# A change to a kernel

A Trainium2 kernel in raw Bass. Each change is traced through the code before it is run; then its result is given, and at the end why.

## The inputs

From the reference program:

~~~python
kernel_name = 'mk_conv_seq_d4_conv_nhwc384_r4_5c7c70'
~~~

The reference program's inputs, by name, type and shape:

~~~text
x: float32 [8, 16, 16, 96]
L0_conv_w1: float32 [16, 9, 8, 12, 12, 2]
L0_conv_b1: float32 [16, 9, 8, 12, 2]
L0_conv_norm1_w: float32 [96]
L0_conv_norm1_b: float32 [96]
L0_conv_norm2_w: float32 [96]
L0_conv_norm2_b: float32 [96]
L0_conv_mlp_w1: float32 [96, 384]
L0_conv_mlp_b1: float32 [384]
L0_conv_mlp_w2: float32 [384, 96]
L0_conv_mlp_b2: float32 [96]
L1_conv_Wu: float32 [96, 192]
L1_conv_bu: float32 [192]
L1_conv_Wv: float32 [96, 192]
L1_conv_bv: float32 [192]
L1_conv_Wo: float32 [192, 96]
L1_conv_bo: float32 [96]
L1_conv_r1_pw: float32 [1, 128]
L1_conv_r1_pb: float32 [128]
L1_conv_r1_lw: float32 [3, 128, 128]
L1_conv_r1_lb: float32 [3, 128]
L1_conv_r1_ow: float32 [128, 192]
L1_conv_r1_ob: float32 [192]
L1_conv_r2_pw: float32 [1, 128]
L1_conv_r2_pb: float32 [128]
L1_conv_r2_lw: float32 [3, 128, 128]
L1_conv_r2_lb: float32 [3, 128]
L1_conv_r2_ow: float32 [128, 192]
L1_conv_r2_ob: float32 [192]
L2_conv_ln_g: float32 [96]
L2_conv_ln_b: float32 [96]
L2_conv_w_in: float32 [384, 96]
L2_conv_w_out: float32 [96, 192]
L2_conv_f_wih_fw: float32 [288, 192]
L2_conv_f_whh_fw: float32 [288, 96]
L2_conv_f_bih_fw: float32 [288]
L2_conv_f_bhh_fw: float32 [288]
L2_conv_f_wih_rv: float32 [288, 192]
L2_conv_f_whh_rv: float32 [288, 96]
L2_conv_f_bih_rv: float32 [288]
L2_conv_f_bhh_rv: float32 [288]
L2_conv_b_wih_fw: float32 [288, 192]
L2_conv_b_whh_fw: float32 [288, 96]
L2_conv_b_bih_fw: float32 [288]
L2_conv_b_bhh_fw: float32 [288]
L2_conv_b_wih_rv: float32 [288, 192]
L2_conv_b_whh_rv: float32 [288, 96]
L2_conv_b_bih_rv: float32 [288]
L2_conv_b_bhh_rv: float32 [288]
L3_conv_ln_g: float32 [96]
L3_conv_ln_b: float32 [96]
L3_conv_w_in: float32 [384, 96]
L3_conv_w_out: float32 [96, 192]
L3_conv_f_wih_fw: float32 [288, 192]
L3_conv_f_whh_fw: float32 [288, 96]
L3_conv_f_bih_fw: float32 [288]
L3_conv_f_bhh_fw: float32 [288]
L3_conv_f_wih_rv: float32 [288, 192]
L3_conv_f_whh_rv: float32 [288, 96]
L3_conv_f_bih_rv: float32 [288]
L3_conv_f_bhh_rv: float32 [288]
L3_conv_b_wih_fw: float32 [288, 192]
L3_conv_b_whh_fw: float32 [288, 96]
L3_conv_b_bih_fw: float32 [288]
L3_conv_b_bhh_fw: float32 [288]
L3_conv_b_wih_rv: float32 [288, 192]
L3_conv_b_whh_rv: float32 [288, 96]
L3_conv_b_bih_rv: float32 [288]
L3_conv_b_bhh_rv: float32 [288]
~~~

## The kernel

This version passes the check below. Parts that the changes do not touch are left out, as marked.

~~~python
from contextlib import ExitStack
import numpy as np
import concourse.bass as bass
from concourse import mybir
F32 = mybir.dt.float32
F16 = mybir.dt.float16
ALU = mybir.AluOpType
ACT = mybir.ActivationFunctionType
P = 128
BATCH, SIDE, C = 8, 16, 96
SEQ = SIDE * SIDE
TOKENS = BATCH * SEQ
TILES = TOKENS // P
HALVES = SEQ // P
BANK = 512
# ... lines 16 to 20 left out
FQ = FREQS // QUARTERS
COMPLEX = 2 * BLOCK
HIDDEN = 4 * C
CHUNKS = 2
D1 = CHUNKS * C
LAGS = 2 * SIDE - 1
RPE = 128
DEPTH = 3
GRUS = ("f_%s_fw", "b_%s_rv", "f_%s_rv", "b_%s_fw")
GATES = 3
STEPS = 16
CHUNK_COUNT = SEQ // STEPS
RING = 2 * STEPS
GROUPS = 2
AFTER_0 = 0.6
PER = 2 * BATCH
def flat(ap):
    return ap.rearrange("p a b -> p (a b)")
# ... lines 39 to 41 left out
    def __init__(self, nc, ctx, name, stream, out, eps, centred=True):
        sb = lambda n, shape: ctx.enter_context(nc.sbuf_tensor(f"{name}_{n}", shape, F32))
        sem = lambda n: ctx.enter_context(nc.semaphore(f"{name}_{n}"))
        self.stream, self.out, self.eps, self.centred = stream, out, eps, centred
        self.stats = sb("stats", [P, TILES, 6])
        self.moments = sb("moments", [P, TILES, 2])
        self.power = sb("power", [P, TILES])
        self.exponent = sb("exponent", [P, TILES])
        self.guess = sb("guess", [P, TILES])
        self.work = sb("work", [P, TILES])
        self.rstd = sb("rstd", [P, TILES])
        self.chained = sem("chained")
        self.power_ready = sem("power_ready")
        self.guess_ready = sem("guess_ready")
        self.rows_ready = sem("rows_ready")
def norm_vector(e, n):
    count = 0
    def link(ins):
        nonlocal count
        count += 1
        ins.then_inc(n.chained, 1)
        e.wait_ge(n.chained, count)
    e.memset(n.exponent[:], -0.5).then_inc(n.power_ready, 1)
    for i in range(TILES):
        last = e.bn_stats(n.stats[:, i, :], n.stream[:, i, :])
    link(last)
    for i in range(TILES):
        last = e.bn_aggr(n.moments[:, i, :], n.stats[:, i, :])
# ... lines 70 to 82 left out
    for i in range(TILES):
# ... lines 84 to 89 left out
        ins.then_inc(n.rows_ready, 1)
def norm_gpsimd(e, n):
    e.wait_ge(n.power_ready, 2)
    e.tensor_tensor(n.guess[:], n.power[:], n.exponent[:], ALU.pow).then_inc(n.guess_ready, 1)
def transposes(e, n, ident, banks, turned):
# ... lines 95 to 101 stand in the diff
        w_raw = sb("w_raw", [C, FREQS * COMPLEX])
        w_for = [sb("w_for_re", [C, FREQS, 32]), sb("w_for_im", [C, FREQS, 32])]
        bias = sb("bias", [P, FQ * BLOCKS])
        dft = sb("dft", [P, HALVES, 2 * FREQS])
# ... lines 106 to 112 stand in the diff
        by_freq = spread[0:FQ].rearrange("p f n b -> p (f n b)")[:, 0:BATCH * BLOCKS * QUARTERS * COMPLEX]\
            .rearrange("p (b n m) -> p b n m", b=BATCH, n=BLOCKS)
        shift0 = sb("shift0", [C, 1])
        loaded = sem("loaded")
        w_loaded = sem("w_loaded")
        chained = sem("chained")
# ... lines 119 to 127 left out
        turned = sem("turned")
        turn_saved_v = sem("turn_saved_v")
        turn_saved_s = sem("turn_saved_s")
        inverted = sem("inverted")
# ... lines 132 to 141 stand in the diff
                e.dma_start(dft[:], d["dft"]).then_inc(loaded, 16)
                e.dma_start(mask[:], d["mask"]).then_inc(loaded, 16)
# ... lines 144 to 157 stand in the diff
                e.tensor_scalar(shift0[:], affine[:, 1:2], float(SIDE), None, ALU.mult).then_inc(chained, 1)
                e.wait_ge(evacuated, BATCH)
                e.wait_ge(chained, 1)
                e.tensor_scalar(spectrum[:, 0, :], spectrum[:, 0, :], shift0[:], None, ALU.add).then_inc(shifted, 1)
                e.wait_ge(shifted, 1)
                for n in range(0, BLOCKS, 2):
                    e.tensor_scalar(spread[:, :, n, :], spectrum[:], mask[:, n:n + 1], None, ALU.mult)\
# ... lines 165 to 170 stand in the diff
                        ins = e.tensor_tensor(
                            mixed[:, :, f].rearrange("p (n b) -> p n b", b=BATCH),
# ... lines 173 to 178 stand in the diff
                    src = banks[m % 8][0:FQ, :].rearrange("p (b j m) -> p b j m", b=4, j=QUARTERS)[:, :, :, 0:COMPLEX]
                    dst = by_freq[:, b0:b0 + 4, n, :].rearrange("p b (j m) -> p b j m", j=QUARTERS)
                    e.tensor_copy(dst, src).then_inc(turn_saved_v, 1)
# ... lines 182 to 219 left out
            def _(e):
                e.wait_ge(loaded, 48)
                for b in range(BATCH):
# ... lines 223 to 227 left out
                    last.then_inc(transformed, 1)
                e.wait_ge(w_ready, 5)
# ... lines 230 to 235 stand in the diff
                            last = e.matmul(banks[k][32 * j:32 * j + 32, f8 * 64:(f8 + 1) * 64],
                                            w_for[part][:, freq, :], flat(spread[:, 2 * freq + part, :, :]),
# ... lines 238 to 243 stand in the diff
                    if m >= 8:
                        e.wait_ge(turn_saved_v if m % 2 == 0 else turn_saved_s, (m - 8) // 2 + 1)
                    for b in range(4):
                        last = e.transpose(banks[m % 8][0:FQ, b * P:(b + 1) * P], mixed[:, n * BATCH + b0 + b, :], ident[:])
                    last.then_inc(turned, 1)
                e.wait_ge(turn_saved_v, 8)
                e.wait_ge(turn_saved_s, 8)
                for g in range(4):
                    half, pair = g // 2, g % 2
                    out = banks[g][:, 0:4 * C].rearrange("p (b n o) -> p b n o", b=4, n=BLOCKS)
                    for k in range(2 * QUARTERS):
                        j, part = divmod(k, 2)
# ... lines 256 to 262 stand in the diff
        sem = lambda n: ctx.enter_context(nc.semaphore("mlp_" + n))
        KH = HIDDEN // P
        NB = TOKENS // BANK
# ... lines 266 to 269 left out
        loaded, turned, scaled = sem("loaded"), sem("turned"), sem("scaled")
        up, activated, down, added, base = sem("up"), sem("activated"), sem("down"), sem("added"), sem("base")
        norm = Norm(nc, ctx, "mlpn", spatial, rows, 1e-5)
        with nc.Block() as block:
            @block.sync
            def _(e):
                for dst, name in ((w1, "L0_mlp_w1"), (w2, "L0_mlp_w2"), (b1, "L0_mlp_b1"), (b2, "L0_mlp_b2"), (affine, "L0_norm2")):
                    e.dma_start(dst[:], d[name]).then_inc(loaded, 16)
            @block.gpsimd
            def _(e):
                norm_gpsimd(e, norm)
                e.wait_ge(loaded, 80)
                e.tensor_tensor(residual[:], residual[:], b2[:].unsqueeze(1).to_broadcast([P, TILES, C]), ALU.add)\
                    .then_inc(base, 1)
            @block.vector
            def _(e):
                norm_vector(e, norm)
                e.wait_ge(base, 1)
                for k in range(NB):
                    e.wait_ge(down, k + 1)
                    e.tensor_tensor(stream[:, 4 * k:4 * k + 4, :], residual[:, 4 * k:4 * k + 4, :],
                                    banks[6 + k % 2][:, 0:4 * C].rearrange("p (t c) -> p t c", c=C), ALU.add)\
                        .then_inc(added, 1)
# ... lines 293 to 307 left out
            def _(e):
                transposes(e, norm, ident, banks, turned)
                e.wait_ge(scaled, NB)
                for k in range(NB + 1):
# ... lines 312 to 318 left out
                    if k >= 1:
                        q = k - 1
                        e.wait_ge(activated, KH * k)
                        if q >= 2:
                            e.wait_ge(added, q - 1)
                        for t in range(4):
                            for m in range(KH):
                                last = e.matmul(banks[6 + q % 2][:, t * C:(t + 1) * C],
# ... lines 327 to 425 stand in the diff
    n = SIDE - abs(lag)
    to, of = (slice(lag, SIDE), slice(0, n)) if lag >= 0 else (slice(0, n), slice(-lag, SIDE))
    return to, of
def toeplitz(nc, d, stream, ident, coef, weights):
    with ExitStack() as ctx:
        sb = lambda n, shape, dt=F32: ctx.enter_context(nc.sbuf_tensor("l1_" + n, shape, dt))
        sem = lambda n: ctx.enter_context(nc.semaphore("l1_" + n))
        NB = TOKENS // BANK
        NDIAG = 4
        rows = sb("rows", [P, TILES, C])
# ... lines 436 to 439 left out
        acc = sb("acc", [C, CHUNKS, TOKENS])
        diag = sb("diag", [C, NDIAG, C])
        base = sb("base", [P, TILES, C])
        loaded, turned, copied = sem("loaded"), sem("turned"), sem("copied")
        uv_done, v_ready, u_ready = sem("uv_done"), sem("v_ready"), sem("u_ready")
        diag_ready, diag_used, conv_done = sem("diag_ready"), sem("diag_used"), sem("conv_done")
        acc_step, summed, gated, projected, added, based = (sem("acc_step"), sem("summed"), sem("gated"),
                                                            sem("projected"), sem("added"), sem("based"))
        norm = Norm(nc, ctx, "l1n", stream, rows, 1e-6, centred=False)
        splits = [WeightSplit(nc, ctx, w) for w in weights]
        banks = [ctx.enter_context(nc.psum_tensor(f"l1_bank{i}", [P, BANK], F32)) for i in range(8)]
        def bank_of(uv, m, k):
            return 4 + (4 * (2 * uv + m) + k) % 4
        with nc.Block() as block:
            @block.sync
            def _(e):
                for dst, name in ((w_uv, "L1_w_uv"), (b_uv, "L1_b_uv"), (w_o, "L1_w_o"), (b_o, "L1_b_o")):
                    e.dma_start(dst[:], d[name]).then_inc(loaded, 16)
                for split in splits:
                    split.load(e, d)
# ... lines 460 to 476 left out
            def _(e):
                norm_vector(e, norm)
                steps = 0
                for m in range(CHUNKS):
                    e.wait_ge(v_ready, NB * (m + 1))
                    for i, (axis, lag) in enumerate(DVE_LAGS):
# ... lines 483 to 492 left out
                        e.wait_ge(acc_step, steps)
# ... lines 494 to 508 stand in the diff
                    e.tensor_tensor(stream[:, 4 * k:4 * k + 4, :], base[:, 4 * k:4 * k + 4, :],
                                    banks[k][:, 0:4 * C].rearrange("p (t c) -> p t c", c=C), ALU.add)\
                        .then_inc(added, 1)
            @block.scalar
            def _(e):
                for k in range(NB):
                    e.wait_ge(turned, 4 * k + 4)
# ... lines 516 to 529 left out
            def _(e):
# ... lines 531 to 547 left out
                for m in range(CHUNKS):
                    for i, (axis, lag) in enumerate(PE_LAGS):
                        e.wait_ge(diag_ready, m * len(PE_LAGS) + i + 1)
                        to, of = shifted(v, axis, lag)
                        for k in range(NB):
# ... lines 553 to 558 left out
                            last = e.matmul(row(to, dst), diag[:, (m * len(PE_LAGS) + i) % NDIAG, :], row(of, src),
                                            start=(i == 0), stop=(i == len(PE_LAGS) - 1))
# ... lines 561 to 568 stand in the diff
                            last = e.matmul(banks[k][:, t * C:(t + 1) * C], v[:, m, tile * P:(tile + 1) * P], w_o[:, m, :],
                                            start=(m == 0), stop=(m == CHUNKS - 1))
                    last.then_inc(projected, 1)
class GruWeights:
    def __init__(self, nc, ctx, layer):
        n = len(GRUS) * GATES
        self.layer = layer
        self.hidden = ctx.enter_context(nc.sbuf_tensor(f"{layer}_w_hidden", [C + 1, 2, n, P], F16))
        self.input = ctx.enter_context(nc.sbuf_tensor(f"{layer}_w_input", [C + 1, 2, CHUNKS, n, P], F16))
class WeightSplit:
    def __init__(self, nc, ctx, weights):
        n = len(GRUS) * GATES
        layer = weights.layer
        hidden_raw = ctx.enter_context(nc.sbuf_tensor(f"{layer}_w_hidden_raw", [C + 1, n, P], F32))
        input_raw = ctx.enter_context(nc.sbuf_tensor(f"{layer}_w_input_raw", [C + 1, CHUNKS, n, P], F32))
        self.raw = ((hidden_raw, f"{layer}_whh", weights.hidden), (input_raw, f"{layer}_wih", weights.input))
        self.loaded = ctx.enter_context(nc.semaphore(f"{layer}_w_raw_loaded"))
        self.hi_ready = ctx.enter_context(nc.semaphore(f"{layer}_w_hi_ready"))
        self.lo_ready = ctx.enter_context(nc.semaphore(f"{layer}_w_lo_ready"))
    def load(self, e, d):
        for raw, name, _ in self.raw:
            e.dma_start(raw[:], d[name]).then_inc(self.loaded, 16)
    def hi(self, e):
        e.wait_ge(self.loaded, 32)
        for raw, _, parts in self.raw:
            e.activation(parts[:, 0], raw[:], ACT.Copy).then_inc(self.hi_ready, 1)
    def lo(self, e):
        for i, (raw, _, parts) in enumerate(self.raw):
            e.wait_ge(self.hi_ready, i + 1)
            e.tensor_tensor(parts[:, 1], raw[:], parts[:, 0], ALU.subtract).then_inc(self.lo_ready, 1)
def gru_layer(nc, d, layer, stream, ident, weights, out_dram=None):
    with ExitStack() as outer:
        sbo = lambda n, shape, dt=F32: outer.enter_context(nc.sbuf_tensor(f"{layer}_{n}", shape, dt))
        gate = sbo("gate", [C, CHUNKS, TOKENS])
        history = sbo("history", [C, SEQ, GROUPS, PER])
# ... lines 604 to 612 left out
def gru_input(nc, d, layer, stream, ident, forward, backward, gate, w_out, w_loaded):
    with ExitStack() as ctx:
        sb = lambda n, shape, dt=F32: ctx.enter_context(nc.sbuf_tensor(f"{layer}i_{n}", shape, dt))
        sem = lambda n: ctx.enter_context(nc.semaphore(f"{layer}i_{n}"))
        NB = TOKENS // BANK
        TB = BANK // BATCH
        rows = sb("rows", [P, TILES, C])
# ... lines 620 to 622 left out
        loaded, turned, scaled, projected = sem("loaded"), sem("turned"), sem("scaled"), sem("projected")
        hi_ready, lo_ready, gate_ready, filled, reversed_ = (sem("hi_ready"), sem("lo_ready"), sem("gate_ready"),
                                                                    sem("filled"), sem("reversed"))
        norm = Norm(nc, ctx, f"{layer}n", stream, rows, 1e-5)
        banks = [ctx.enter_context(nc.psum_tensor(f"{layer}i_bank{i}", [P, BANK], F32)) for i in range(8)]
# ... lines 628 to 631 left out
            def _(e):
                e.dma_start(w_in[:], d[f"{layer}_w_in"]).then_inc(loaded, 16)
                e.dma_start(affine[:], d[f"{layer}_ln"]).then_inc(loaded, 16)
                e.dma_start(w_out[:], d[f"{layer}_w_out"]).then_inc(w_loaded, 16)
            @block.gpsimd
            def _(e):
                norm_gpsimd(e, norm)
                e.wait_ge(norm.guess_ready, 1)
                for i, x in enumerate((forward, backward)):
                    for part in range(2):
                        e.memset(x[0:C, part, :, SEQ:, :], 0.0).then_inc(filled, 1)
                        e.wait_ge(filled, 4 * i + 2 * part + 1)
                        e.memset(x[C:C + 1, part, 1, :, :], 1.0 - part).then_inc(filled, 1)
                        e.wait_ge(filled, 4 * i + 2 * part + 2)
            @block.vector
            def _(e):
                norm_vector(e, norm)
                for i, (m, k) in enumerate(order[:INNER]):
                    cols = slice(k * TB, (k + 1) * TB)
                    e.wait_ge(hi_ready, i + 1)
                    e.tensor_tensor(forward[0:C, 1, m, cols, :], banks[4 + i % 4][0:C, :].rearrange("p (t b) -> p t b", b=BATCH),
                                    forward[0:C, 0, m, cols, :], ALU.subtract).then_inc(lo_ready, 1)
                e.wait_ge(lo_ready, INNER)
                for part in range(2):
                    for m in range(CHUNKS):
                        e.tensor_copy(backward[0:C, part, m, 0:SEQ, :], forward[0:C, part, m, SEQ - 1::-1, :]).then_inc(reversed_, 1)
# ... lines 658 to 674 left out
            def _(e):
                transposes(e, norm, ident, banks, turned)
                e.wait_ge(loaded, 32)
                e.wait_ge(scaled, NB)
                x_all = flat(xT[:])
                for i, (m, k) in enumerate(order):
                    if i >= 4:
                        done = i - 3
                        e.wait_ge(lo_ready, min(done, INNER))
                        if done > INNER:
                            e.wait_ge(gate_ready, done - INNER)
                    e.matmul(banks[4 + i % 4][0:C, :], w_in[:, m * C:(m + 1) * C], x_all[:, k * BANK:(k + 1) * BANK],
                             start=True, stop=True).then_inc(projected, 1)
def gru_steps(nc, layer, weights, forward, backward, history):
    with ExitStack() as ctx:
        sb = lambda n, shape, dt=F32: ctx.enter_context(nc.sbuf_tensor(f"{layer}s_{n}", shape, dt))
        sem = lambda n: ctx.enter_context(nc.semaphore(f"{layer}s_{n}"))
        pairs = lambda n, shape, dt=F32: [sb(f"{n}{g}", shape, dt) for g in range(GROUPS)]
# ... lines 693 to 714 stand in the diff
                done = 0
                def prepare(ins):
                    nonlocal done
                    done += 1
                    ins.then_inc(prepared, 1)
# ... lines 720 to 766 stand in the diff
                e.wait_ge(prepared, 1)
                e.activation(warm[:], warm[:], ACT.Sigmoid)
                e.wait_ge(prepared, PREPARED)
                with e.Fori(0, TURNS):
                    for q in range(RING):
                        p, s = divmod(q, STEPS)
# ... lines 773 to 786 stand in the diff
                with e.Fori(0, TURNS) as turn:
                    for p in range(2):
                        chunk = turn * 2 + p
# ... lines 790 to 799 stand in the diff
            @block.tensor
            def _(e):
# ... lines 802 to 826 left out
                with e.Fori(0, TURNS) as turn:
                    for q in range(RING):
# ... lines 829 to 833 left out
                        for g in range(GROUPS):
# ... lines 835 to 841 stand in the diff
                            e.wait_ge(hi_ready[g], q + 1)
# ... lines 843 to 846 left out
                            e.wait_ge(lo_ready[g], q + 1)
                            for gate in (2, 0, 1):
# ... lines 849 to 860 stand in the diff
        sem = lambda n: ctx.enter_context(nc.semaphore(f"{layer}o_{n}"))
        NB = TOKENS // BANK
        y = sb("y", [C, CHUNKS, SEQ, BATCH])
        s_tok = sb("s_tok", [C, CHUNKS, BATCH, SEQ])
        summed, silu_done, gated, projected, added, stored = (sem("summed"), sem("silu_done"), sem("gated"),
                                                             sem("projected"), sem("added"), sem("stored"))
        banks = [ctx.enter_context(nc.psum_tensor(f"{layer}o_bank{i}", [P, BANK], F32)) for i in range(NB)]
# ... lines 868 to 887 left out
            def _(e):
                for m in range(CHUNKS):
                    e.wait_ge(summed, m + 1)
                    for h in range(2):
                        part = y[:, m, h * P:(h + 1) * P, :]
                        e.activation(part, part, ACT.Silu).then_inc(silu_done, 1)
            @block.tensor
            def _(e):
                e.wait_ge(w_loaded, 16)
                e.wait_ge(gated, 2 * CHUNKS)
                for k in range(NB):
                    for t in range(4):
                        b, half = divmod(4 * k + t, HALVES)
                        for m in range(CHUNKS):
                            last = e.matmul(banks[k][:, t * C:(t + 1) * C], s_tok[:, m, b, half * P:(half + 1) * P], w_out[:, m, :],
                                            start=(m == 0), stop=(m == CHUNKS - 1))
                    last.then_inc(projected, 1)
            if out_dram is not None:
                @block.sync
                def _(e):
                    for k in range(NB):
                        e.wait_ge(added, k + 1)
                        e.dma_start(out_dram[:, 4 * k:4 * k + 4, :], stream[:, 4 * k:4 * k + 4, :]).then_inc(stored, 16)
                    e.wait_ge(stored, 16 * NB)
def build(nc, d, out):
    with ExitStack() as ctx:
        stream = ctx.enter_context(nc.sbuf_tensor("stream", [P, TILES, C], F32))
        ident = ctx.enter_context(nc.sbuf_tensor("ident", [P, P], F32))
        coef = ctx.enter_context(nc.sbuf_tensor("coef", [C, CHUNKS, 2, LAGS], F32))
        loaded_x = ctx.enter_context(nc.semaphore("loaded_x"))
        with nc.Block() as block:
            @block.sync
# ... lines 920 to 927 stand in the diff
        gru_layer(nc, d, "L3", stream, ident, weights[1], out.rearrange("(t p) c -> p t c", p=P))
# ... lines 929 to 938 left out
    pos = np.arange(1 - SIDE, SIDE).reshape(1, LAGS)
# ... lines 940 to 968 left out
    for layer in ("L2", "L3"):
# ... lines 970 to 995 left out
~~~

## The check

Each version is built for the chip and then run in the instruction-level simulator with its race detector on. The run must end, and the outputs must be finite and agree with the reference within bounds. A version can fail by a data race, a semaphore race, a deadlock, NaN or inf, wrong values, a read of memory that it has not written, or a refusal by the build. The simulator fills memory that was never written with NaN and refuses most reads of bytes that still belong to an earlier tile.

## Change 1, to the kernel above

~~~diff
--- before.py
+++ after.py
@@ -95,7 +95,14 @@
     for i in range(TILES):
         e.wait_ge(n.rows_ready, i + 1)
         e.transpose(banks[i // 4][0:C, (i % 4) * P:(i % 4 + 1) * P], n.out[:, i, :], ident[:]).then_inc(turned, 1)
-def fourier(nc, d, stream, ident, loaded_x, x_bytes):
+def fourier(nc, d, stream, ident, coef, loaded_x, x_bytes):
+    with ExitStack() as ctx:
+        rows, spatial, residual = (ctx.enter_context(nc.sbuf_tensor("l0_" + n, [P, TILES, C], F32))
+                                   for n in ("rows", "spatial", "residual"))
+        banks = [ctx.enter_context(nc.psum_tensor(f"l0_bank{i}", [P, BANK], F32)) for i in range(8)]
+        mix_frequencies(nc, d, stream, ident, coef, loaded_x, x_bytes, rows, spatial, residual, banks)
+        mlp(nc, d, stream, spatial, residual, rows, banks, ident)
+def mix_frequencies(nc, d, stream, ident, coef, loaded_x, x_bytes, rows, spatial, residual, banks):
     with ExitStack() as ctx:
         sb = lambda n, shape, dt=F32: ctx.enter_context(nc.sbuf_tensor("l0_" + n, shape, dt))
         sem = lambda n: ctx.enter_context(nc.semaphore("l0_" + n))
@@ -106,7 +113,6 @@
         idft = sb("idft", [FQ, QUARTERS * 2 * HALVES, P])
         mask = sb("mask", [C, BLOCKS])
         affine = sb("affine", [C, 2])
-        rows = sb("rows", [P, TILES, C])
         spectrum = sb("spectrum", [C, 2 * FREQS, BATCH])
         spread = sb("spread", [C, 2 * FREQS, BLOCKS, BATCH])
         mixed = sb("mixed", [P, BLOCKS * BATCH, FQ])
@@ -132,10 +138,8 @@
         stream_s = sem("stream_s")
         xs_ready = sem("xs_ready")
         norm = Norm(nc, ctx, "l0n", stream, rows, 1e-5)
-        spatial = sb("spatial", [P, TILES, C])
-        residual = sb("residual", [P, TILES, C])
-        banks = [ctx.enter_context(nc.psum_tensor(f"l0_bank{i}", [P, BANK], F32)) for i in range(8)]
         PRODUCT_BANKS = -(-FQ // 8)
+        rpe = Coefficients(nc, ctx, coef, ident, banks[PRODUCT_BANKS:])
         with nc.Block() as block:
             @block.sync
             def _(e):
@@ -144,14 +148,17 @@
                 e.dma_start(affine[:], d["L0_norm1"]).then_inc(loaded, 16)
                 e.dma_start(w_raw[:], d["L0_w1"]).then_inc(w_loaded, 16)
                 e.dma_start(bias[:], d["L0_b1"]).then_inc(w_loaded, 16)
+                rpe.load(e, d)
                 e.dma_start(idft[:], d["idft"]).then_inc(w_loaded, 16)
             @block.gpsimd
             def _(e):
                 for w in w_for:
                     e.memset(w[:, :, COMPLEX:32], 0.0).then_inc(w_ready, 1)
                 norm_gpsimd(e, norm)
+                rpe.guesses(e)
             @block.vector
             def _(e):
+                rpe.prepare(e)
                 e.wait_ge(loaded_x, x_bytes)
                 norm_vector(e, norm)
                 e.wait_ge(loaded, 48)
@@ -165,6 +172,9 @@
                         .then_inc(spread_ready, 1)
                 bias_v = bias[:].rearrange("p (f n) -> p f n", n=BLOCKS)
                 for k in range(PRODUCT_BANKS):
+                    if k <= DEPTH:
+                        rpe.normalise(e, k)
+                        rpe.turned_copy(e, k)
                     f0, f1 = 8 * k, min(FQ, 8 * k + 8)
                     e.wait_ge(products, k + 1)
                     for f in range(f0, f1):
@@ -173,6 +183,7 @@
                             banks[k][:, (f - f0) * 64:(f - f0 + 1) * 64].rearrange("p (n b) -> p n b", b=BATCH),
                             bias_v[:, f, :].unsqueeze(2).to_broadcast([P, BLOCKS, BATCH]), ALU.add)
                     ins.then_inc(biased, 1)
+                rpe.finish(e)
                 for m in range(0, 16, 2):
                     e.wait_ge(turned, m + 1)
                     n, b0 = m // 2, 4 * (m % 2)
@@ -230,6 +241,12 @@
                 e.wait_ge(spread_ready, BLOCKS)
                 for f in range(FQ):
                     k, f8 = divmod(f, 8)
+                    if f8 == 0 and k <= DEPTH:
+                        rpe.layer(e, k)
+                    if f8 == 5 and k <= DEPTH:
+                        rpe.turn(e, k)
+                    if f == FQ - 1:
+                        rpe.output(e)
                     for part in range(2):
                         for j in range(QUARTERS):
                             freq = j * FQ + f
@@ -238,6 +255,7 @@
                                             start=(part == 0), stop=(part == 1), skip_group_check=True)
                     if f8 == 7 or f == FQ - 1:
                         last.then_inc(products, 1)
+                e.wait_ge(rpe.finished, 1)
                 for m in range(16):
                     n, b0 = m // 2, 4 * (m % 2)
                     e.wait_ge(relu_done, n + 1)
@@ -256,7 +274,6 @@
                         rhs = by_freq[:, 4 * pair:4 * pair + 4, :, j * COMPLEX + part:(j + 1) * COMPLEX:2]
                         last = e.matmul(out, idft[:, k * HALVES + half, :], rhs, start=(k == 0), stop=(k == 2 * QUARTERS - 1))
                     last.then_inc(inverted, 1)
-        mlp(nc, d, stream, spatial, residual, rows, banks, ident)
 def mlp(nc, d, stream, spatial, residual, rows, banks, ident):
     with ExitStack() as ctx:
         sb = lambda n, shape, dt=F32: ctx.enter_context(nc.sbuf_tensor("mlp_" + n, shape, dt))
@@ -327,99 +344,101 @@
                                                 hidden[:, q % 2, m, t * P:(t + 1) * P], w2[:, m, :],
                                                 start=(m == 0), stop=(m == KH - 1))
                         last.then_inc(down, 1)
-def coefficients(nc, d, coef, ident, constants_loaded, constants_bytes):
-    with ExitStack() as ctx:
+class Coefficients:
+    def __init__(self, nc, ctx, coef, ident, banks):
         sb = lambda n, shape, dt=F32: ctx.enter_context(nc.sbuf_tensor("rpe_" + n, shape, dt))
         sem = lambda n: ctx.enter_context(nc.semaphore("rpe_" + n))
-        pos = sb("pos", [1, LAGS])
-        ones = sb("ones", [1, LAGS])
-        rows = sb("rows", [1, 2, 2 + DEPTH, RPE])
-        lw = sb("lw", [RPE, 2, DEPTH * RPE])
-        ow = sb("ow", [RPE, 2, D1])
-        ob = sb("ob", [C, 2, CHUNKS])
-        x = sb("x", [LAGS, 2, RPE])
-        stats = sb("stats", [LAGS, 2, 6])
-        moments = sb("moments", [LAGS, 2, 2])
-        power, guess, work, exponent = (sb("power", [LAGS, 2]), sb("guess", [LAGS, 2]), sb("work", [LAGS, 2]),
-                                        sb("exponent", [LAGS, 2]))
-        y = sb("y", [LAGS, 2, RPE])
-        y_turned = sb("y_turned", [RPE, 2, LAGS])
-        layer_bank = ctx.enter_context(nc.psum_tensor("rpe_layer", [LAGS, 2, RPE], F32))
-        turn_bank = ctx.enter_context(nc.psum_tensor("rpe_turn", [RPE, 2, LAGS], F32))
-        out_bank = ctx.enter_context(nc.psum_tensor("rpe_out", [C, CHUNKS, 2, LAGS], F32))
-        loaded, chained, product = sem("loaded"), sem("chained"), sem("product")
-        power_ready, guessed, y_ready, turned, y_saved = (sem("power_ready"), sem("guessed"), sem("y_ready"),
-                                                          sem("turned"), sem("y_saved"))
-        with nc.Block() as block:
-            @block.sync
-            def _(e):
-                for dst, name in ((pos, "pos"), (rows, "rpe_rows"), (lw, "rpe_lw"), (ow, "rpe_ow"), (ob, "rpe_ob")):
-                    e.dma_start(dst[:], d[name]).then_inc(loaded, 16)
-            @block.tensor
-            def _(e):
-                e.wait_ge(loaded, 80)
-                e.wait_ge(constants_loaded, constants_bytes)
-                e.wait_ge(chained, 1)
-                for i in range(DEPTH + 1):
-                    for a in range(2):
-                        if i == 0:
-                            e.matmul(layer_bank[:, a, :], pos[:], rows[:, a, 0, :], start=True, stop=False)
-                        else:
-                            e.matmul(layer_bank[:, a, :], y_turned[:, a, :], lw[:, a, (i - 1) * RPE:i * RPE],
-                                     start=True, stop=False)
-                        e.matmul(layer_bank[:, a, :], ones[:], rows[:, a, 1 + i, :], start=False, stop=True)\
-                            .then_inc(product, 1)
-                    e.wait_ge(y_ready, 2 * i + 2)
-                    for a in range(2):
-                        e.transpose(turn_bank[:, a, :], y[:, a, :], ident[0:LAGS, 0:LAGS]).then_inc(turned, 1)
-                    e.wait_ge(y_saved, i + 1)
-                for a in range(2):
-                    for m in range(CHUNKS):
-                        e.matmul(out_bank[:, m, a, :], ow[:, a, m * C:(m + 1) * C], y_turned[:, a, :],
-                                 start=True, stop=True).then_inc(product, 1)
-            @block.gpsimd
-            def _(e):
-                for i in range(DEPTH + 1):
-                    e.wait_ge(power_ready, i + 2)
-                    e.tensor_tensor(guess[:], power[:], exponent[:], ALU.pow).then_inc(guessed, 1)
-            @block.vector
-            def _(e):
-                count = 0
-                def link(ins):
-                    nonlocal count
-                    count += 1
-                    ins.then_inc(chained, 1)
-                    e.wait_ge(chained, count)
-                link(e.memset(ones[:], 1.0))
-                e.memset(exponent[:], -0.5).then_inc(power_ready, 1)
-                for i in range(DEPTH + 1):
-                    e.wait_ge(product, 2 * i + 2)
-                    if i == 0:
-                        link(e.tensor_scalar(x[:], layer_bank[:], 0.0, None, ALU.max))
-                    else:
-                        link(e.tensor_copy(x[:], layer_bank[:]))
-                    for a in range(2):
-                        last = e.bn_stats(stats[:, a, :], x[:, a, :])
-                    link(last)
-                    for a in range(2):
-                        last = e.bn_aggr(moments[:, a, :], stats[:, a, :])
-                    link(last)
-                    link(e.tensor_tensor(work[:], moments[:, :, 0], moments[:, :, 0], ALU.mult))
-                    e.scalar_tensor_tensor(out=power[:], in0=moments[:, :, 1], scalar=1e-6, in1=work[:],
-                                           op0=ALU.add, op1=ALU.add).then_inc(power_ready, 1)
-                    e.wait_ge(guessed, i + 1)
-                    link(e.tensor_tensor(work[:], guess[:], guess[:], ALU.mult))
-                    link(e.tensor_tensor(work[:], work[:], power[:], ALU.mult))
-                    link(e.tensor_scalar(work[:], work[:], -0.5, 1.5, ALU.mult, ALU.add))
-                    link(e.tensor_tensor(work[:], work[:], guess[:], ALU.mult))
-                    for a in range(2):
-                        e.tensor_scalar(y[:, a, :], x[:, a, :], 0.0, work[:, a:a + 1], ALU.max, ALU.mult).then_inc(y_ready, 1)
-                    e.wait_ge(turned, 2 * i + 2)
-                    e.tensor_copy(y_turned[:], turn_bank[:]).then_inc(y_saved, 1)
-                e.wait_ge(product, 2 * DEPTH + 2 + 2 * CHUNKS)
-                e.tensor_tensor(coef[:], out_bank[:], ob[:].rearrange("p a m -> p m a").unsqueeze(3)
-                                .to_broadcast([C, CHUNKS, 2, LAGS]), ALU.add)
-PE_LAGS = [(axis, lag) for axis, lags in ((0, range(-3, 4)), (1, range(-3, 4))) for lag in lags]
+        self.coef, self.ident = coef, ident
+        self.pos = sb("pos", [1, LAGS])
+        self.ones = sb("ones", [1, LAGS])
+        self.rows = sb("rows", [1, 2, 2 + DEPTH, RPE])
+        self.lw = sb("lw", [RPE, 2, DEPTH * RPE])
+        self.ow = sb("ow", [RPE, 2, D1])
+        self.ob = sb("ob", [C, 2, CHUNKS])
+        self.x = sb("x", [LAGS, 2, RPE])
+        self.stats = sb("stats", [LAGS, 2, 6])
+        self.moments = sb("moments", [LAGS, 2, 2])
+        self.power, self.guess, self.work, self.exponent = (sb("power", [LAGS, 2]), sb("guess", [LAGS, 2]),
+                                                            sb("work", [LAGS, 2]), sb("exponent", [LAGS, 2]))
+        self.y = sb("y", [LAGS, 2, RPE])
+        self.y_turned = sb("y_turned", [RPE, 2, LAGS])
+        self.layer_bank = banks[0][0:LAGS, 0:2 * RPE].rearrange("p (a f) -> p a f", a=2)
+        self.turn_bank = banks[1][0:RPE, 0:2 * LAGS].rearrange("p (a f) -> p a f", a=2)
+        self.out_bank = banks[2][0:C, 0:CHUNKS * 2 * LAGS].rearrange("p (m a f) -> p m a f", m=CHUNKS, a=2)
+        self.loaded, self.chained, self.product = sem("loaded"), sem("chained"), sem("product")
+        self.power_ready, self.guessed, self.y_ready = sem("power_ready"), sem("guessed"), sem("y_ready")
+        self.turned, self.y_saved = sem("turned"), sem("y_saved")
+        self.finished = sem("finished")
+        self.links = 0
+    def load(self, e, d):
+        for dst, name in ((self.pos, "pos"), (self.rows, "rpe_rows"), (self.lw, "rpe_lw"), (self.ow, "rpe_ow"), (self.ob, "rpe_ob")):
+            e.dma_start(dst[:], d[name]).then_inc(self.loaded, 16)
+    def layer(self, e, i):
+        if i == 0:
+            e.wait_ge(self.loaded, 80)
+            e.wait_ge(self.chained, 1)
+        else:
+            e.wait_ge(self.y_saved, i)
+        for a in range(2):
+            if i == 0:
+                e.matmul(self.layer_bank[:, a, :], self.pos[:], self.rows[:, a, 0, :], start=True, stop=False)
+            else:
+                e.matmul(self.layer_bank[:, a, :], self.y_turned[:, a, :], self.lw[:, a, (i - 1) * RPE:i * RPE],
+                         start=True, stop=False)
+            e.matmul(self.layer_bank[:, a, :], self.ones[:], self.rows[:, a, 1 + i, :], start=False, stop=True)\
+                .then_inc(self.product, 1)
+    def turn(self, e, i):
+        e.wait_ge(self.y_ready, 2 * i + 2)
+        for a in range(2):
+            e.transpose(self.turn_bank[:, a, :], self.y[:, a, :], self.ident[0:LAGS, 0:LAGS]).then_inc(self.turned, 1)
+    def output(self, e):
+        e.wait_ge(self.y_saved, DEPTH + 1)
+        for a in range(2):
+            for m in range(CHUNKS):
+                e.matmul(self.out_bank[:, m, a, :], self.ow[:, a, m * C:(m + 1) * C], self.y_turned[:, a, :],
+                         start=True, stop=True).then_inc(self.product, 1)
+    def guesses(self, e):
+        for i in range(DEPTH + 1):
+            e.wait_ge(self.power_ready, i + 2)
+            e.tensor_tensor(self.guess[:], self.power[:], self.exponent[:], ALU.pow).then_inc(self.guessed, 1)
+    def link(self, e, ins):
+        self.links += 1
+        ins.then_inc(self.chained, 1)
+        e.wait_ge(self.chained, self.links)
+    def prepare(self, e):
+        self.link(e, e.memset(self.ones[:], 1.0))
+        e.memset(self.exponent[:], -0.5).then_inc(self.power_ready, 1)
+    def normalise(self, e, i):
+        x, power, guess, work, moments = self.x, self.power, self.guess, self.work, self.moments
+        e.wait_ge(self.product, 2 * i + 2)
+        if i == 0:
+            self.link(e, e.tensor_scalar(x[:], self.layer_bank, 0.0, None, ALU.max))
+        else:
+            self.link(e, e.tensor_copy(x[:], self.layer_bank))
+        for a in range(2):
+            last = e.bn_stats(self.stats[:, a, :], x[:, a, :])
+        self.link(e, last)
+        for a in range(2):
+            last = e.bn_aggr(moments[:, a, :], self.stats[:, a, :])
+        self.link(e, last)
+        self.link(e, e.tensor_tensor(work[:], moments[:, :, 0], moments[:, :, 0], ALU.mult))
+        e.scalar_tensor_tensor(out=power[:], in0=moments[:, :, 1], scalar=1e-6, in1=work[:],
+                               op0=ALU.add, op1=ALU.add).then_inc(self.power_ready, 1)
+        e.wait_ge(self.guessed, i + 1)
+        self.link(e, e.tensor_tensor(work[:], guess[:], guess[:], ALU.mult))
+        self.link(e, e.tensor_tensor(work[:], work[:], power[:], ALU.mult))
+        self.link(e, e.tensor_scalar(work[:], work[:], -0.5, 1.5, ALU.mult, ALU.add))
+        self.link(e, e.tensor_tensor(work[:], work[:], guess[:], ALU.mult))
+        for a in range(2):
+            e.tensor_scalar(self.y[:, a, :], x[:, a, :], 0.0, work[:, a:a + 1], ALU.max, ALU.mult).then_inc(self.y_ready, 1)
+    def turned_copy(self, e, i):
+        e.wait_ge(self.turned, 2 * i + 2)
+        e.tensor_copy(self.y_turned[:], self.turn_bank).then_inc(self.y_saved, 1)
+    def finish(self, e):
+        e.wait_ge(self.product, 2 * DEPTH + 2 + 2 * CHUNKS)
+        e.tensor_tensor(self.coef[:], self.out_bank, self.ob[:].rearrange("p a m -> p m a").unsqueeze(3)
+                        .to_broadcast([C, CHUNKS, 2, LAGS]), ALU.add).then_inc(self.finished, 1)
+PE_LAGS = [(axis, lag) for axis, lags in ((0, range(-4, 4)), (1, range(-4, 4))) for lag in lags]
 PE_LAGS.sort(key=lambda al: al != (0, 0))
 DVE_LAGS = [(axis, lag) for axis in range(2) for lag in sorted(range(1 - SIDE, SIDE), key=abs) if (axis, lag) not in PE_LAGS]
 def shifted(v, axis, lag):
@@ -494,15 +513,17 @@
                         e.scalar_tensor_tensor(out=row(to, acc), in0=row(of, v), scalar=a, in1=row(to, acc),
                                                op0=ALU.mult, op1=ALU.add).then_inc(acc_step, 1)
                         steps += 1
-                    e.wait_ge(acc_step, steps)
-                    for k in range(NB):
-                        cols = slice(k * BANK, (k + 1) * BANK)
+                e.wait_ge(acc_step, steps)
+                for k in range(NB):
+                    cols = slice(k * BANK, (k + 1) * BANK)
+                    for m in range(CHUNKS):
                         e.wait_ge(conv_done, m + 1)
                         e.tensor_tensor(acc[:, m, cols], acc[:, m, cols], banks[4 * m + k][0:C, :], ALU.add)\
                             .then_inc(summed, 1)
-                    e.wait_ge(summed, NB * (m + 1))
-                    e.wait_ge(u_ready, NB * (m + 1))
-                    e.tensor_tensor(v[:, m, :], acc[:, m, :], u[:, m, :], ALU.mult).then_inc(gated, 1)
+                    for m in range(CHUNKS):
+                        e.wait_ge(summed, CHUNKS * k + m + 1)
+                        e.wait_ge(u_ready, NB * m + k + 1)
+                        e.tensor_tensor(v[:, m, cols], acc[:, m, cols], u[:, m, cols], ALU.mult).then_inc(gated, 1)
                 e.wait_ge(based, 1)
                 for k in range(NB):
                     e.wait_ge(projected, k + 1)
@@ -561,8 +582,8 @@
                         last.then_inc(diag_used, 1)
                     e.wait_ge(diag_used, (m + 1) * len(PE_LAGS))
                     e.sem_inc(conv_done, 1)
-                e.wait_ge(gated, CHUNKS)
                 for k in range(NB):
+                    e.wait_ge(gated, CHUNKS * (k + 1))
                     for t in range(4):
                         tile = 4 * k + t
                         for m in range(CHUNKS):
@@ -693,22 +714,21 @@
         each = lambda n: [sem(f"{n}{g}") for g in range(GROUPS)]
         reset = pairs("reset", [C, 2, PER, 2])
         cand = pairs("cand", [C, 2, PER, 2])
-        update = pairs("update", [C, 2, PER, 3])
-        WIDE = 3 * PER
-        terms = pairs("terms", [C, RING, WIDE + 2])
-        h_hi = pairs("h_hi", [C + 1, 2, PER, 3], F16)
+        keep = pairs("keep", [C, 2, PER])
+        renew = pairs("renew", [C, 2, PER, 2])
+        terms = pairs("terms", [C, 2, PER, 2])
+        states = pairs("states", [C, RING, PER, 2])
+        h_hi = pairs("h_hi", [C + 1, 2, PER, 2], F16)
         h_lo = pairs("h_lo", [C, 2, PER], F16)
         rz = [[ctx.enter_context(nc.psum_tensor(f"{layer}s_rz{g}{p}", [P, STEPS, 2, PER], F32)) for p in range(2)] for g in range(GROUPS)]
         nn = [[ctx.enter_context(nc.psum_tensor(f"{layer}s_nn{g}{p}", [P, STEPS, PER, 2], F32)) for p in range(2)] for g in range(GROUPS)]
         warm = sb("warm", [C, 1])
         prepared = sem("prepared")
-        gates_summed, reset_ready = each("gates_summed"), each("reset_ready")
-        cand_ready, tanh_ready = each("cand_ready"), each("tanh_ready")
-        hi_ready, state_ready, lo_ready = each("hi_ready"), each("state_ready"), each("lo_ready")
+        gates_summed, activated, cand_ready = each("gates_summed"), each("activated"), each("cand_ready")
+        updated, hi_ready, lo_ready = each("updated"), each("hi_ready"), each("lo_ready")
         chunk_done, chunk_saved, ring_free = sem("chunk_done"), sem("chunk_saved"), sem("ring_free")
-        PREPARED = 1 + 6 * GROUPS + 2 * GROUPS
+        PREPARED = 1 + 7 * GROUPS
         TURNS = SEQ // RING
-        ring_of = lambda g, q: terms[g][:, q % RING, :]
         with nc.Block() as block:
             @block.vector
             def _(e):
@@ -720,47 +740,57 @@
                     e.wait_ge(prepared, done)
                 prepare(e.memset(warm[:], 0.0))
                 for g in range(GROUPS):
-                    for buffer in (reset[g], update[g], terms[g], h_hi[g], h_lo[g]):
+                    for buffer in (reset[g], renew[g], terms[g], states[g], h_hi[g], h_lo[g]):
                         prepare(e.memset(buffer[:], 0.0))
                     prepare(e.memset(h_hi[g][C:C + 1], 1.0))
-                for g in range(GROUPS):
-                    for x in range(2):
-                        prepare(e.memset(update[g][:, x, :, 1], -1.0))
-                for s in (state_ready[1], hi_ready[0], hi_ready[1], lo_ready[0]):
-                    e.sem_inc(s, 1)
+                for s, n in ((updated[1], 2), (hi_ready[0], 1), (hi_ready[1], 1), (lo_ready[0], 1)):
+                    e.sem_inc(s, n)
+                BEFORE = (0, 2)
                 def candidate(g, q):
                     p, s = divmod(q, STEPS)
                     x = q % 2
-                    e.wait_ge(reset_ready[g], q + 1)
+                    e.wait_ge(activated[g], 3 * q + 1)
                     e.tensor_tensor_scan(flat(cand[g][:, x]), flat(reset[g][:, x]), flat(nn[g][p][0:C, s]), 0.0,
                                          ALU.mult, ALU.add).then_inc(cand_ready[g], 1)
+                def kept_part(g, q):
+                    x = q % 2
+                    e.wait_ge(activated[g], 3 * q + 2)
+                    e.tensor_tensor(terms[g][:, x, :, 1], keep[g][:, x], states[g][:, (q - 1) % RING, :, 1], ALU.mult)\
+                        .then_inc(updated[g], 1)
                 def new_state(g, q):
                     x = q % 2
-                    e.wait_ge(tanh_ready[g], q + 1)
-                    e.tensor_tensor_scan(flat(h_hi[g][0:C, x]), flat(update[g][:, x]), ring_of(g, q)[:, 1:1 + WIDE], 0.0,
+                    e.wait_ge(activated[g], 3 * q + 3)
+                    e.wait_ge(updated[g], 2 * q + 1 + BEFORE[g])
+                    e.tensor_tensor_scan(flat(h_hi[g][0:C, x]), flat(renew[g][:, x]), flat(terms[g][:, x]), 0.0,
                                          ALU.mult, ALU.add).then_inc(hi_ready[g], 1)
-                    e.tensor_tensor_scan(ring_of(g, q + 1)[:, 0:WIDE], flat(update[g][:, x]), ring_of(g, q)[:, 1:1 + WIDE], 0.0,
-                                         ALU.mult, ALU.add).then_inc(state_ready[g], 1)
-                def rest(g, q, count):
-                    e.wait_ge(state_ready[g], count)
-                    e.tensor_tensor(h_lo[g][:, q % 2], ring_of(g, q + 1)[:, 2:2 + WIDE:3], h_hi[g][0:C, q % 2, :, 2],
+                    e.tensor_tensor_scan(flat(states[g][:, q % RING]), flat(renew[g][:, x]), flat(terms[g][:, x]), 0.0,
+                                         ALU.mult, ALU.add).then_inc(updated[g], 1)
+                    if q == RING - 1:
+                        e.sem_inc(activated[g], -3 * RING)
+                def rest(g, q):
+                    e.wait_ge(updated[g], 2 * q + 2 + BEFORE[g])
+                    e.tensor_tensor(h_lo[g][:, q % 2], states[g][:, q % RING, :, 1], h_hi[g][0:C, q % 2, :, 1],
                                     ALU.subtract).then_inc(lo_ready[g], 1)
                 with e.Fori(0, TURNS):
                     for q in range(RING):
                         if q % STEPS == 0:
                             e.wait_ge(ring_free, q // STEPS + 1)
+                        if q == STEPS:
+                            e.sem_inc(ring_free, -2)
                         candidate(0, q)
-                        rest(1, q - 1, q + 1)
+                        rest(1, q - 1)
+                        kept_part(0, q)
                         if q % STEPS == 0:
                             e.sem_inc(chunk_done, 1)
                         new_state(0, q)
-                        rest(0, q, q + 1)
+                        rest(0, q)
                         candidate(1, q)
+                        kept_part(1, q)
                         new_state(1, q)
-                    for s in (*reset_ready, *tanh_ready, *state_ready):
-                        e.sem_inc(s, -RING)
-                    e.sem_inc(ring_free, -2)
-                rest(1, -1, 1)
+                        if q == RING - 1:
+                            for g in range(GROUPS):
+                                e.sem_inc(updated[g], -2 * RING)
+                rest(1, -1)
                 e.sem_inc(chunk_done, 1)
             @block.scalar
             def _(e):
@@ -773,14 +803,15 @@
                         x = q % 2
                         for g in range(GROUPS):
                             e.wait_ge(gates_summed[g], q + 1)
-                            e.activation(reset[g][:, x, :, 1], rz[g][p][0:C, s, 0], ACT.Sigmoid).then_inc(reset_ready[g], 1)
-                            e.activation(update[g][:, x, :, 2], rz[g][p][0:C, s, 1], ACT.Sigmoid)
+                            e.activation(reset[g][:, x, :, 1], rz[g][p][0:C, s, 0], ACT.Sigmoid).then_inc(activated[g], 1)
+                            e.activation(keep[g][:, x], rz[g][p][0:C, s, 1], ACT.Sigmoid).then_inc(activated[g], 1)
+                            e.activation(renew[g][:, x, :, 1], rz[g][p][0:C, s, 1], ACT.Sigmoid, scale=-1.0)
+                            if q == RING - 1:
+                                e.sem_inc(gates_summed[g], -RING)
                             e.wait_ge(cand_ready[g], q + 1)
-                            places = ring_of(g, q)[:, 1:1 + WIDE].rearrange("p (a b) -> p a b", b=3)[:, :, 0::2]
-                            e.activation(places, cand[g][:, x, :, 1:2].to_broadcast([C, PER, 2]), ACT.Tanh)\
-                                .then_inc(tanh_ready[g], 1)
-                    for s in (*gates_summed, *cand_ready):
-                        e.sem_inc(s, -RING)
+                            e.activation(terms[g][:, x, :, 0], cand[g][:, x, :, 1], ACT.Tanh).then_inc(activated[g], 1)
+                            if q == RING - 1:
+                                e.sem_inc(cand_ready[g], -RING)
             @block.gpsimd
             def _(e):
                 e.sem_inc(ring_free, 2)
@@ -790,10 +821,8 @@
                         first = chunk * STEPS
                         e.wait_ge(chunk_done, chunk + 2)
                         for g in range(GROUPS):
-                            e.tensor_copy(history[:, bass.ds(first, STEPS - 1), g, :],
-                                          terms[g][:, p * STEPS + 1:(p + 1) * STEPS, 2:2 + WIDE:3])
-                            last = e.tensor_copy(history[:, bass.ds(first + STEPS - 1, 1), g, :],
-                                                 terms[g][:, (p + 1) * STEPS % RING, None, 2:2 + WIDE:3])
+                            last = e.tensor_copy(history[:, bass.ds(first, STEPS), g, :],
+                                                 states[g][:, p * STEPS:(p + 1) * STEPS, :, 1])
                         last.then_inc(chunk_saved, 1)
                         e.wait_ge(chunk_saved, chunk + 1)
                         e.sem_inc(ring_free, 1)
@@ -835,7 +864,7 @@
                             def add(gate, wp, xp, j):
                                 mine = slice(j * BATCH, (j + 1) * BATCH)
                                 rows = C if xp else C + 1
-                                rhs = h_lo[g][:, x, mine] if xp else h_hi[g][:, x, mine, 2]
+                                rhs = h_lo[g][:, x, mine] if xp else h_hi[g][:, x, mine, 1]
                                 dst = nn[g][p][:, s, mine, 0] if gate == 2 else rz[g][p][:, s, gate, mine]
                                 return e.matmul(dst, weights.hidden[0:rows, wp, GATES * (2 * g + j) + gate, :], rhs,
                                                 start=False, stop=False, skip_group_check=True)
@@ -849,12 +878,13 @@
                                 for j in range(2):
                                     last = add(gate, 0, 1, j)
                             last.then_inc(gates_summed[g], 1)
+                            if q == RING - 1:
+                                e.sem_inc(hi_ready[g], -RING)
+                                e.sem_inc(lo_ready[g], -RING)
                             due = round((s + (AFTER_0 if g == 0 else 1)) * len(ahead) / STEPS)
                             for product in ahead[sent:due]:
                                 run(product)
                             sent = due
-                    for s in (*hi_ready, *lo_ready):
-                        e.sem_inc(s, -RING)
 def gru_output(nc, layer, stream, gate, history, w_out, w_loaded, out_dram):
     with ExitStack() as ctx:
         sb = lambda n, shape, dt=F32: ctx.enter_context(nc.sbuf_tensor(f"{layer}o_{n}", shape, dt))
@@ -920,8 +950,7 @@
             def _(e):
                 e.dma_start(ident[:], d["ident"]).then_inc(loaded_x, 16)
                 e.dma_start(stream[:], d["x"].rearrange("(t p) c -> p t c", p=P)).then_inc(loaded_x, 16)
-        coefficients(nc, d, coef, ident, loaded_x, 32)
-        fourier(nc, d, stream, ident, loaded_x, 32)
+        fourier(nc, d, stream, ident, coef, loaded_x, 32)
         weights = [GruWeights(nc, ctx, layer) for layer in ("L2", "L3")]
         toeplitz(nc, d, stream, ident, coef, weights)
         gru_layer(nc, d, "L2", stream, ident, weights[0])
~~~

### Trace

1. Hunks in order.
   - `fourier` splits: an outer context holds `rows`, `spatial`, `residual` and eight banks; `mix_frequencies` and then `mlp` run inside it.
   - `coefficients` becomes the class `Coefficients`. Its three PSUM tensors become views of `banks[PRODUCT_BANKS:]`, its steps are woven into the sync, gpsimd, vector and tensor streams, and `finished` is new.
   - `PE_LAGS` goes from `range(-3, 4)` to `range(-4, 4)` on each axis.
   - The toeplitz tail becomes k-outer, with `summed`, `u_ready` and `gated` recounted.
   - The GRU gets `keep`, `renew`, smaller `terms`, a `states` ring, merged semaphores `activated` and `updated`, and decrements placed inside the loop.
   - The history copy is one copy per group, `h_hi` is read at index 1, and `build` drops the separate block.

2. Bank views. The FREQS line is left out. A 16 by 9 half spectrum gives 144, so FQ = 36, PRODUCT_BANKS = 5 and the views are banks 5, 6, 7. The layer view takes 31 partitions by 256 columns, the turn view 128 by 62, the output view 96 by 124. Each fits a 512-column bank.

3. Could an earlier user still hold banks 5 to 7? The tensor queue reaches `rpe.layer(e, 0)` after `e.wait_ge(spread_ready, BLOCKS)`. The spread follows `shifted`, which follows `e.wait_ge(evacuated, BATCH)`, so the spectrum reads are over. A later user is `banks[m % 8]` in the transposes, behind `e.wait_ge(rpe.finished, 1)`. `finish` is the last vector reader of bank 7, and its completion follows the reads of 5 and 6.

4. Progress of tensor against vector.
   - k=0: layer 0 waits loaded 80 (five DMAs) and chained 1 (the ones memset). It gives product 2, and `normalise(0)` waits 2. y_ready reaches 2, `turn(0)` at f=5 waits 2, turned 2 leads to y_saved 1, and products 1 follows at f=7.
   - k=1: layer 1 waits y_saved 1. The vector engine sends that copy before it waits products 1, but `biased` of k=0 is needed by no tensor wait here.
   - k=3: y_saved becomes 4.
   - f=35: `output` waits 4, and product becomes 8+4=12. `finish` waits 2*3+2+4=12. The vector engine reaches it after products 5, which tensor sends after `output`. No cycle.

5. Power loop: `prepare` gives power_ready 1 and `normalise(i)` makes it i+2, which gpsimd waits for. In gpsimd order `norm_gpsimd` comes first and depends only on the vector norm, which precedes `normalise`. Closed.

6. Accumulation bits. A starting matmul clears its whole bank in the quadrants written (the Trainium skill's page "PSUM — Partial Sum Buffer"). In bank 5 the group of a=0 ends before a=1 starts. Product groups sit in banks 0 to 4 and finish part 1 before the next f. No open group is cleared.

7. Removed block: its tensor queue waited loaded_x 32 before using `ident`. Now `turn` reads ident after spread_ready, hence after the vector's `e.wait_ge(loaded_x, x_bytes)`. `ob` is read after product 12, which follows loaded 80. `coef` is written before the block ends, and toeplitz comes later.

8. Space in the mix phase, bytes per partition: stream, ident, coef 7152; three row buffers 18432; w_raw 13824; w_for 36864; bias 1152; dft 2304; idft 8192; spectrum 9216; spread 73728; mixed 9216; norm about 0.8K; rpe about 12.4K. That is near 193K against about 212,800. It fits by well over 5 KiB.

9. Lags: each axis has 8 PE lags, 16 in all, and 46 vector lags. (0,0) stays first and covers the whole bank with start. diag_used waits 16 and 32 through `len(PE_LAGS)`. The first vector lag is now (0,4) instead of (0,-4), so its target rows are 4..15. Whether `acc` is initialised generally stands in left-out lines 483 to 492; nothing printed ties it to a sign.

10. Toeplitz tail. k=0: conv_done 1, add; conv_done 2, add; summed is 2 and the waits are 1 and 2; u_ready waits are 1 and 5; gated 2. k=3: summed 8, u_ready waits 4 and 8, gated 8. Does gating overwrite `v` while the convolution reads it? conv_done 2 is behind every diag_used, and the vector lags end at acc_step. Tensor waits gated 2(k+1) before writing `banks[k]`; that bank was read in iteration k, before its gating. Later iterations read banks k' and 4+k', different ones. Clean.

11. GRU arithmetic: renew index 0 is 0, terms index 0 is tanh n, so scan item 0 gives n. Item 1 gives (1-z)n + keep*h, since the second Sigmoid has scale -1. The state lies at index 1, and `h_lo`, `h_hi` and history all read 1. Row C of `h_hi` is 1.0 at every index. PREPARED: 1 + (6+1)*2 = 15 agrees with the memsets.

12. Counts, group 0: at q=0 kept makes updated 1, `new_state` waits 1, then 2, and rest waits 2. At q=31: 63, wait 63, 64, wait 64, then -64. Group 1 starts at 2: `rest(1,-1)` waits 2; q=0 kept makes 3, wait 3; at q=31 the wait is 65, and -64 leaves 1 or 2 with the last scan in flight. The next `rest` waits 2, so that scan must land. Activated: candidate 3q+1, kept 3q+2, state 3q+3, and -96 after the wait of 96. Only the vector queue waits on it.

13. Tensor: hi_ready[0] has 1+31 at q=31, the wait is 32, and -32 leaves 0 or 1 until scan 31. lo_ready[1] gets its first increment from `rest(1,-1)`. Scalar subtracts from gates_summed and cand_ready only after waiting 32 on each. No decrement belongs to another engine's wait.

14. Same-engine reads, which the Vector page says need a semaphore: kept(0,q) reads states[q-1] after rest(0,q-1) waited updated 2q; kept(1,q) comes after rest(1,q-1) waited 2q+2. The scans wait for kept. Renew has no increment, but Tanh follows it in the ScalarE FIFO and signals.

15. Reuse: keep and renew slot x returns at q+2, behind gates_summed, which needs lo_ready, which needs updated after both scans. The extra read of rz stands before Tanh, so hi_ready still orders it before the group's next matmul.

16. Ring: ring_free starts at 2. Turn 0 waits 1 and 2, then -2 gives 0. chunk_done becomes 2 at q=16 after rest(1,15), so chunk 0 (states 0..15) is complete and copied, giving 1. Turn 1 q=0 waits 1 before states[0] is overwritten; q=16 waits 2, needing chunk 1, whose chunk_done 3 came at turn 1 q=0. The last: 16 increments plus the final one give 17, and chunk 15 waits 17.

17. Weighing: no printed line yields a fault. The riskiest new access is the use of banks 5 to 7 by the coefficient network, closed by `e.wait_ge(spread_ready, BLOCKS)` before and `e.wait_ge(rpe.finished, 1)` after. The residual doubt is the hidden initialisation of `acc` under the new first lag. The forecast is a pass.

Verdict before the run: it passes the check (chance of passing: 82 in 100).

### Result

The version passed the check.

## Why change 1 passed

A near version failed with a data race:

~~~text
PsumBankConflict: PSUM bank conflict (core 0): PE WRITE(l0_bank7) and the earlier DVE READ(l0_bank7) both use PSUM bank 7, partitions 0-31, and nothing orders them: the earlier instruction is DVE instruction #155 and engine PE is only synchronized with DVE instructions through #154.
Prior Instruction I-314 : DVE TensorTensor wait:S[rpe_product]>=12 out=[dt.float32@coef_set:[[124, 96], [1, 124]]] in=[dt.float32@l0_bank7_set:[[512, 96], [1, 124]], dt.float32@rpe_ob_set:[[4, 96], [1, 2], [2, 2], [0, 31]]] op=AluOpType.add 
[cut]
~~~

From that version to this one (the hunks that bear on the fault; 2 others are left out):

~~~diff
--- before.py
+++ after.py
@@ -256,4 +256,5 @@
                     if f8 == 7 or f == FQ - 1:
                         last.then_inc(products, 1)
+                e.wait_ge(rpe.finished, 1)
                 for m in range(16):
                     n, b0 = m // 2, 4 * (m % 2)
@@ -368,4 +369,5 @@
         self.power_ready, self.guessed, self.y_ready = sem("power_ready"), sem("guessed"), sem("y_ready")
         self.turned, self.y_saved = sem("turned"), sem("y_saved")
+        self.finished = sem("finished")
         self.links = 0
     def load(self, e, d):
@@ -436,5 +438,5 @@
         e.wait_ge(self.product, 2 * DEPTH + 2 + 2 * CHUNKS)
         e.tensor_tensor(self.coef[:], self.out_bank, self.ob[:].rearrange("p a m -> p m a").unsqueeze(3)
-                        .to_broadcast([C, CHUNKS, 2, LAGS]), ALU.add)
+                        .to_broadcast([C, CHUNKS, 2, LAGS]), ALU.add).then_inc(self.finished, 1)
 PE_LAGS = [(axis, lag) for axis, lags in ((0, range(-4, 4)), (1, range(-4, 4))) for lag in lags]
 PE_LAGS.sort(key=lambda al: al != (0, 0))
~~~

The easiest place to break is PSUM bank 7. The change makes `out_bank` a view of `banks[2]` of the list passed in. The message shows that view is `l0_bank7`, with 96 partitions of 124 columns. The vector engine reads it in `finish`, and the tensor engine later writes the same bank through `banks[m % 8]`.

In the near version nothing tied the two. `finish` waited for `rpe_product` at 12, but its `tensor_tensor` into `coef` incremented nothing. The message names that DVE TensorTensor as instruction #155, with PE synchronized only through #154, and reports the later PE write to the bank, partitions 0-31, as a conflict.

Here the read carries `.then_inc(self.finished, 1)` and the tensor queue runs `e.wait_ge(rpe.finished, 1)` before the transposes, so their first write of bank 7 follows completion of the read. Two other hunks between the versions are not printed; the message names only this pair of accesses, and the printed hunks order it.

The rule that decides is in the message: a PE write and a DVE read of one bank and quadrant must be ordered. The Trainium skill's PSUM page agrees, by bank and quadrant, and says that on trn2 such an overlap raises `PSUM_COLLISION` and mostly gives the reader wrong data. In the old kernel the network had its own PSUM tensors and its own `nc.Block()`, run before `fourier`.

The trace in hindsight. Steps 3 and 17 decided it: both name `e.wait_ge(rpe.finished, 1)` as what separates the bank 7 read from the transposes. Step 7 holds as well: `turn` follows `e.wait_ge(spread_ready, BLOCKS)`, and the spread follows the vector engine's wait on `loaded_x`. Step 2 rested on the left-out FREQS line; the message's `l0_bank7` for the output view agrees with five product banks. Step 9 left open how `acc` is initialised, in left-out lines; the pass settles that doubt for the simulator. Step 8's space total leaned on the same guessed size, and the build's acceptance settles it.

To carry over. When separate PSUM tensors become views of banks another phase reuses, check that the last reader of each view is known complete before the next writer's first write there, for instance by an increment on that reader, or on a later compute instruction of its engine, that the next writer's engine waits for.
